# A change to a kernel

A Trainium2 kernel in Tile for eight cores. Each change is traced through the code before it is run; then its result is given, and at the end why.

## The inputs

From the reference program:

~~~python
kernel_name = 'mk_conv_preact_d2_conv_nchw512_9f81dd'
~~~

The reference program's inputs, by name, type and shape, before any split over the cores:

~~~text
x: bfloat16 [8, 512, 64, 64]
L0_conv_Wq: bfloat16 [512, 512]
L0_conv_bq: bfloat16 [512]
L0_conv_Wk: bfloat16 [512, 512]
L0_conv_bk: bfloat16 [512]
L0_conv_Wv: bfloat16 [512, 512]
L0_conv_bv: bfloat16 [512]
L1_conv_norm_g: bfloat16 [512]
L1_conv_norm_b: bfloat16 [512]
L1_conv_in_proj_w: bfloat16 [512, 128]
L1_conv_conv_w: bfloat16 [256, 4]
L1_conv_conv_b: bfloat16 [256]
L1_conv_x_proj_w: bfloat16 [40, 256]
L1_conv_dt_proj_w: bfloat16 [256, 8]
L1_conv_dt_proj_b: bfloat16 [256]
L1_conv_A_log: bfloat16 [256, 16]
L1_conv_D_param: bfloat16 [256]
L1_conv_out_proj_w: bfloat16 [128, 256]
L1_conv_proj_w: bfloat16 [512, 512]
L1_conv_proj_b: bfloat16 [512]
L1_conv_skip_scale: bfloat16 [1]
~~~

## The kernel

This version passes the check below.

~~~python
from contextlib import ExitStack
import concourse.bass as bass
import concourse.tile as tile
from concourse import mybir
from concourse.libnrt import PhysicalAddress, get_dma_mask_from_physical
from concourse.replica_groups import logical_to_physical_core_id
F = mybir.ActivationFunctionType
ALU = mybir.AluOpType
AX = mybir.AxisListType
f32 = mybir.dt.float32
bf = mybir.dt.bfloat16
ET = mybir.EngineType
N_CORES = 8
C = 512
NC4 = 4
L = 4096
TM = 1024
TB = [512, 1024, 1024, 1024, 512]
NBLK = len(TB)
T0 = [sum(TB[:i]) for i in range(NBLK)]
DH = 2
S = 16
CS = [2, 4, 6, 12]
NCS = len(CS)
GROUPS = [list(range(N_CORES))]
def input_shard_spec():
    return {"x": (("core_a", "core_b", "hbm"), None, None, None)}
def kernel(tc: tile.TileContext, ins: dict, outs: list) -> None:
    nc = tc.nc
    out = outs[0]
    with ExitStack() as ctx:
        ctx.enter_context(nc.allow_low_precision(reason="bf16 operands, fp32 accumulation"))
        ctx.enter_context(nc.allow_non_contiguous_dma(reason="small parameter columns"))
        _body(nc, tc, ins, out, ctx)
def _body(nc, tc, ins, out, ctx):
    const = ctx.enter_context(tc.tile_pool(name="const", bufs=1))
    dram = ctx.enter_context(tc.tile_pool(name="dram", bufs=1, space=bass.MemoryType.DRAM))
    psm = ctx.enter_context(tc.tile_pool(name="psm", bufs=2, space=bass.MemoryType.PSUM))
    every = [
        dram.tile([N_CORES, 128, NC4 * TB[b]], bf, name=f"every{b}", tag=f"every{b}") for b in range(NBLK)
    ]
    cc = ctx.enter_context(
        tc.collective(replica_groups=GROUPS, shared_outs=[e[:] for e in every], sems=NBLK + 1, alternate_barrier_sems=True)
    )
    ctx.enter_context(tc.manual_schedule())
    def P1(shape, dt, name):
        return const.tile(shape, dt, name=name, tag=name)
    def misc():
        return psm.tile([128, 512], f32, name="m", tag="m")
    pro = ctx.enter_context(ExitStack())
    prs = pro.enter_context(tc.tile_pool(name="pro", bufs=1))
    prp = pro.enter_context(tc.tile_pool(name="prp", bufs=1, space=bass.MemoryType.PSUM))
    def Q(shape, dt, name):
        return prs.tile(shape, dt, name=name, tag=name)
    x_sb = Q([128, NC4, L], bf, "x_sb")
    x0 = P1([128, NC4, TB[0]], bf, "x0")
    xin = ins["x"].rearrange("o (c p) h w -> p (o c) (h w)", p=128)
    for c in range(NC4):
        nc.sync.dma_start(out=x_sb[:, c], in_=xin[:, c])
    pid = nc.sync.partition_id()
    wq = Q([128, 4, 512], bf, "wq")
    wk = Q([128, 4, 512], bf, "wk")
    wv = Q([128, 4, 512], bf, "wv")
    pw = Q([128, 4, 512], bf, "pw")
    ipw = Q([128, 4, 128], bf, "ipw")
    for t_, k_ in ((wq, "L0_conv_Wq"), (wk, "L0_conv_Wk"), (wv, "L0_conv_Wv")):
        nc.sync.dma_start(out=t_[:], in_=ins[k_].rearrange("(n p) k -> p n k", p=128))
    bq_b = P1([128, 4], bf, "bq_b")
    nc.sync.dma_start(out=bq_b[:], in_=ins["L0_conv_bq"].rearrange("(n p) -> p n", p=128))
    nc.sync.dma_start(out=ipw[:], in_=ins["L1_conv_in_proj_w"].rearrange("(n p) k -> p n k", p=128))
    xpw = Q([40, 256], bf, "xpw")
    nc.sync.dma_start(out=xpw[:], in_=ins["L1_conv_x_proj_w"][:, :])
    dpw = Q([128, 2, 8], bf, "dpw")
    nc.sync.dma_start(out=dpw[:], in_=ins["L1_conv_dt_proj_w"].rearrange("(n p) k -> p n k", p=128))
    opw = Q([128, 256], bf, "opw")
    nc.sync.dma_start(out=opw[:], in_=ins["L1_conv_out_proj_w"][:, :])
    ident = P1([128, 128], bf, "ident")
    nc.gpsimd.memset(ident[:], 0.0)
    nc.gpsimd.affine_select(
        out=ident[:], in_=ident[:], compare_op=ALU.not_equal, fill=1.0,
        base=0, pattern=[[-1, 128]], channel_multiplier=1,
    )
    grp = P1([128, 128], f32, "grp")
    nc.gpsimd.memset(grp[:], 1.0 / (16.0 * L))
    g3 = grp[:].rearrange("p (a b) -> p a b", b=16)
    nc.gpsimd.affine_select(
        out=g3, in_=g3, compare_op=ALU.is_ge, fill=0.0,
        base=0, pattern=[[-16, 8], [0, 16]], channel_multiplier=1,
    )
    nc.gpsimd.affine_select(
        out=g3, in_=g3, compare_op=ALU.is_ge, fill=0.0,
        base=15, pattern=[[16, 8], [0, 16]], channel_multiplier=-1,
    )
    ones_c = P1([128, 128], bf, "ones_c")
    nc.vector.memset(ones_c[:], 1.0 / C)
    dummy = P1([128, 1], f32, "dummy")
    nc.vector.memset(dummy[:], 1.0)
    ztile = Q([128, 1024], bf, "ztile")
    nc.gpsimd.memset(ztile[:], 0.0)
    def col(name, n, src):
        raw = P1([128, n], bf, name + "_r")
        nc.sync.dma_start(out=raw[:], in_=src.rearrange("(n p) -> p n", p=128))
        o = P1([128, n], f32, name)
        return o, raw
    cols = {}
    for nm, n, k_ in (
        ("bv16", 4, "L0_conv_bv"), ("norm_g", 4, "L1_conv_norm_g"), ("norm_b", 4, "L1_conv_norm_b"),
        ("conv_b", 2, "L1_conv_conv_b"), ("dt_b", 2, "L1_conv_dt_proj_b"), ("dparam", 2, "L1_conv_D_param"),
        ("proj_b", 4, "L1_conv_proj_b"),
    ):
        cols[nm] = col(nm, n, ins[k_])
    conv_wr = P1([128, 2, 4], bf, "conv_wr")
    nc.sync.dma_start(out=conv_wr[:], in_=ins["L1_conv_conv_w"].rearrange("(n p) k -> p n k", p=128))
    alog = P1([128, 2, S], bf, "alog")
    nc.sync.dma_start(out=alog[:], in_=ins["L1_conv_A_log"].rearrange("(n p) k -> p n k", p=128))
    skip_r = P1([128, 1], bf, "skip_r")
    nc.sync.dma_start(out=skip_r[:], in_=ins["L1_conv_skip_scale"].rearrange("(a b) -> a b", b=1).broadcast_to([128, 1]))
    g_row = Q([128, 512], bf, "g_row")
    nc.sync.dma_start(out=g_row[:], in_=ins["L1_conv_norm_g"].rearrange("(a b) -> a b", a=1).broadcast_to([128, 512]))
    b_row = Q([128, 512], bf, "b_row")
    nc.sync.dma_start(out=b_row[:], in_=ins["L1_conv_norm_b"].rearrange("(a b) -> a b", a=1).broadcast_to([128, 512]))
    nc.sync.dma_start(out=pw[:], in_=ins["L1_conv_proj_w"].rearrange("(n p) k -> p n k", p=128))
    nc.sync.dma_start(out=x0[:], in_=xin[:, :, 0 : TB[0]])
    dgb = []
    for i in range(2):
        d = dram.tile([4, 128, 128 * S], bf, name=f"dgb{i}", tag=f"dgb{i}")
        for tt in range(4):
            nc.sync.dma_start(
                out=d[tt].rearrange("p (a f) -> p a f", a=2), in_=ztile[:].unsqueeze(1).broadcast_to([128, 2, 1024])
            )
        dgb.append(d)
    norm_g, norm_b, conv_b, dt_b, dparam, proj_b, bv16 = (
        cols[k_][0] for k_ in ("norm_g", "norm_b", "conv_b", "dt_b", "dparam", "proj_b", "bv16")
    )
    conv_w = P1([128, 2, 4], f32, "conv_w")
    skip_f = P1([128, 1], f32, "skip_f")
    A_neg = P1([128, 2, S], f32, "A_neg")
    skI = P1([128, 128], bf, "skI")
    dI = P1([128, 2, 128], bf, "dI")
    w_xi = P1([128, 4, 2, 128], bf, "w_xi")
    w_z = P1([128, 2, 128], bf, "w_z")
    w_xpA = P1([128, 2, 24], bf, "w_xpA")
    w_xpB = P1([128, 2, S + NCS], bf, "w_xpB")
    w_dt = P1([8, 256], bf, "w_dt")
    w_o = P1([128, 2, 128], bf, "w_o")
    w_p = P1([128, 4, 512], bf, "w_p")
    bias_o = P1([128, 4], f32, "bias_o")
    o_bf = P1([128, 4, 256], bf, "o_bf")
    r2 = P1([128, 4], f32, "r2")
    q2 = P1([128, 4], f32, "q2")
    nc.gpsimd.tensor_scalar(bv16[:], cols["bv16"][1][:], 16.0, None, ALU.mult)
    for nm in ("norm_g", "norm_b", "conv_b", "dt_b", "dparam", "proj_b"):
        nc.gpsimd.tensor_copy(cols[nm][0][:], cols[nm][1][:])
    nc.gpsimd.tensor_copy(conv_w[:], conv_wr[:])
    nc.gpsimd.tensor_copy(skip_f[:], skip_r[:])
    wc = Q([128, 4, 2, 128], bf, "wc")
    for k in range(4):
        for h in range(2):
            nc.gpsimd.tensor_scalar(wc[:, k, h], ipw[:, h], conv_w[:, h, k : k + 1], None, ALU.mult)
    nc.gpsimd.tensor_scalar(skI[:], ident[:], skip_f[:, 0:1], None, ALU.mult)
    for h in range(2):
        nc.gpsimd.tensor_scalar(dI[:, h], ident[:], dparam[:, h : h + 1], None, ALU.mult)
    pg = Q([128, 4, 512], bf, "pg")
    jb = Q([128, 4, 512], bf, "jb")
    rs = Q([128, 4], f32, "rs")
    bo = Q([128, 4], f32, "bo")
    def wtp(dst, src, rows, eng):
        ps = prp.tile([128, 1024], bf, name="wt", tag="wt", bufs=2)
        w = src[0].shape[0]
        for i, s_ in enumerate(src):
            nc.tensor.transpose(ps[:rows, i * w : (i + 1) * w], s_, ident[:w, :w])
        p = ps[:rows, : len(src) * w]
        if eng == "a":
            nc.scalar.copy(dst, p)
        else:
            nc.vector.tensor_copy(dst, p)
    xs16 = Q([128, 4, 256], f32, "xs16")
    st = Q([128, 4, 2], f32, "st")
    sqj = Q([128, L], bf, "sqj")
    xavp = [prp.tile([128, 2, 256], f32, name=f"xav{i}", tag=f"xav{i}", bufs=1) for i in range(2)]
    xsp = prp.tile([128, 2, 256], f32, name="xsp", tag="xsp", bufs=1)
    def xav_mm(c):
        v = x_sb[:, c].rearrange("p (a i w j) -> p a i w j", a=16, i=4, w=16)
        o = xavp[c // 2][:, c % 2].rearrange("p (a w) -> p a w", w=16)
        for i in range(4):
            for j in range(4):
                nc.tensor.matmul(o, ident[:], v[:, :, i, :, j], start=(i == 0 and j == 0), stop=(i == 3 and j == 3))
    def xs_mm(c):
        v = x_sb[:, c].rearrange("p (n k) -> p n k", k=16)
        for k in range(16):
            nc.tensor.matmul(xsp[:, c - 2], ident[:], v[:, :, k], start=(k == 0), stop=(k == 15))
    st3 = Q([128, 2], f32, "st3")
    HL = L // 2
    for c in range(3):
        nc.scalar.activation(sqj[:], x_sb[:, c], F.Square, accum_out=st[:, c, 1:2])
    nc.scalar.activation(sqj[:, :HL], x_sb[:, 3, :HL], F.Square, accum_out=st3[:, 0:1])
    for c in range(2):
        nc.vector.tensor_reduce(xs16[:, c], x_sb[:, c].rearrange("p (n k) -> p n k", k=16), AX.X, ALU.add)
    nc.vector.tensor_reduce(st[:, 0:2, 0], xs16[:, 0:2], AX.X, ALU.add)
    sqk = Q([128, HL], bf, "sqk")
    nc.vector.scalar_tensor_tensor(sqk[:], x_sb[:, 3, HL:], 1.0, x_sb[:, 3, HL:], ALU.mult, ALU.mult, accum_out=st3[:, 1:2])
    nc.vector.tensor_tensor(st[:, 3, 1:2], st3[:, 0:1], st3[:, 1:2], ALU.add)
    xav_mm(0)
    xav_mm(1)
    xav_mm(2)
    xs_mm(2)
    xs_mm(3)
    xav_mm(3)
    for c in (2, 3):
        nc.scalar.activation(xs16[:, c], xsp[:, c - 2], F.Copy, accum_out=st[:, c, 0:1])
    nc.scalar.activation(dummy[:], dummy[:], F.Abs_reciprocal_sqrt)
    def group_norm_coeffs(stats, r, q, nm):
        ps = misc()
        nc.tensor.matmul(ps[:, 0:8], grp[:], stats[:].rearrange("p c k -> p (c k)"), start=True, stop=True)
        mv = Q([128, 4, 2], f32, "mv" + nm)
        nc.vector.tensor_copy(mv[:].rearrange("p c k -> p (c k)"), ps[:, 0:8])
        va = Q([128, 4], f32, "va" + nm)
        nc.vector.tensor_tensor(va[:], mv[:, :, 0], mv[:, :, 0], ALU.mult)
        nc.vector.tensor_tensor(va[:], mv[:, :, 1], va[:], ALU.subtract)
        nc.vector.tensor_scalar(va[:], va[:], 0.0, 1e-5, ALU.max, ALU.add)
        nc.scalar.activation(r[:], va[:], F.Abs_reciprocal_sqrt)
        nc.vector.scalar_tensor_tensor(q[:], mv[:, :, 0], -1.0, r[:], ALU.mult, ALU.mult)
    r1 = Q([128, 4], f32, "r1")
    q1 = Q([128, 4], f32, "q1")
    group_norm_coeffs(st, r1, q1, "1")
    r1a = Q([128, 4], f32, "r1a")
    nc.vector.tensor_scalar(r1a[:], r1[:], 1.0 / 16.0, None, ALU.mult)
    q1b = Q([128, 4], f32, "q1b")
    nc.vector.tensor_scalar(q1b[:], q1[:], 16.0, None, ALU.mult)
    G = Q([128, 4, 512], bf, "G")
    for ci in range(4):
        ps = misc()
        for oi in range(4):
            nc.tensor.matmul(ps[:], wq[:, oi, ci * 128 : (ci + 1) * 128], wk[:, oi], start=(oi == 0), stop=(oi == 3))
        nc.scalar.copy(G[:, ci], ps[:])
    wkb = Q([128, 4], f32, "wkb")
    ps = misc()
    for ci in range(4):
        for oi in range(4):
            nc.tensor.matmul(ps[:, ci : ci + 1], wk[:, oi, ci * 128 : (ci + 1) * 128], bq_b[:, oi : oi + 1], start=(oi == 0), stop=(oi == 3))
    nc.scalar.copy(wkb[:], ps[:, 0:4])
    xa = Q([128, 4, 256], bf, "xa")
    xv = Q([128, 4, 256], bf, "xv")
    for c in range(NC4):
        nc.vector.tensor_scalar(xa[:, c], xavp[c // 2][:, c % 2], r1a[:, c : c + 1], q1[:, c : c + 1], ALU.mult, ALU.add)
    RT = Q([128, 4, 256], bf, "RT")
    for ci in range(4):
        ps = misc()
        for cj in range(4):
            nc.tensor.matmul(ps[:, :256], G[:, cj, ci * 128 : (ci + 1) * 128], xa[:, cj], start=(cj == 0), stop=(cj == 3))
        nc.scalar.activation(RT[:, ci], ps[:, :256], F.Identity, bias=wkb[:, ci : ci + 1])
    for c in range(NC4):
        nc.vector.tensor_scalar(xv[:, c], xs16[:, c], r1[:, c : c + 1], q1b[:, c : c + 1], ALU.mult, ALU.add)
    wvT = Q([128, 4, 512], bf, "wvT")
    for j in range(4):
        wtp(wvT[:, j], [wv[:, i, j * 128 : (j + 1) * 128] for i in range(4)], 128, "v")
    for oi in range(4):
        nc.vector.scalar_tensor_tensor(pg[:, oi], pw[:, oi], 1.0, g_row[:], ALU.mult, ALU.mult, accum_out=rs[:, oi : oi + 1])
    V = Q([128, 2, 512], bf, "V")
    AT = Q([128, 2, 256], bf, "AT")
    Ab = Q([128, 2, 256], bf, "Ab")
    isq = float(C) ** -0.5
    nc.scalar.activation(dummy[:], dummy[:], F.Exp)
    scp, mxs, es, sms = [], [], [], []
    for n in range(2):
        ps = misc()
        for ci in range(4):
            nc.tensor.matmul(ps[:, :256], RT[:, ci, n * 128 : (n + 1) * 128], xa[:, ci], start=(ci == 0), stop=(ci == 3))
        scp.append(ps)
    for n in range(2):
        mx = Q([128, 1], f32, f"mx{n}")
        nc.vector.tensor_reduce(mx[:], scp[n][:, :256], AX.X, ALU.max)
        nc.vector.tensor_scalar(mx[:], mx[:], -isq, None, ALU.mult)
        e = Q([128, 256], f32, f"e{n}")
        sm = Q([128, 1], f32, f"sm{n}")
        nc.scalar.activation(e[:], scp[n][:, :256], F.Exp, bias=mx[:, 0:1], scale=isq, accum_out=sm[:, 0:1])
        es.append(e)
        sms.append(sm)
    for n in range(2):
        nc.vector.reciprocal(sms[n][:], sms[n][:])
        nc.vector.tensor_scalar(Ab[:, n], es[n][:], sms[n][:, 0:1], None, ALU.mult)
    for oi in range(4):
        nc.vector.scalar_tensor_tensor(jb[:, oi], pw[:, oi], 1.0, b_row[:], ALU.mult, ALU.mult, accum_out=bo[:, oi : oi + 1])
    nc.vector.tensor_tensor(bias_o[:], bo[:], proj_b[:], ALU.add)
    nc.scalar.activation(A_neg[:], alog[:], F.Exp)
    nc.gpsimd.tensor_scalar(A_neg[:], A_neg[:], -1.0, None, ALU.mult)
    nc.scalar.activation(dummy[:], dummy[:], F.Abs_reciprocal_sqrt)
    for m in range(2):
        ps = prp.tile([128, 512], f32, name="wt", tag="wt", bufs=2)
        for ci in range(4):
            nc.tensor.matmul(ps[:], xv[:, ci, m * 128 : (m + 1) * 128], wvT[:, ci], start=(ci == 0), stop=(ci == 3))
        nc.scalar.copy(V[:, m], ps[:])
    for k in range(4):
        wtp(w_xi[:, k].rearrange("p h e -> p (h e)"), [wc[:, k, h] for h in range(2)], 128, "v")
    for m in range(2):
        wtp(AT[:, m], [Ab[:, n, m * 128 : (m + 1) * 128] for n in range(2)], 128, "v" if m else "a")
    st2 = Q([128, 4, 2], f32, "st2")
    so = Q([128, 4], f32, "so")
    so2 = Q([128, 4], f32, "so2")
    w1 = Q([128, 4, 256], f32, "w1")
    xs2 = Q([128, 4, 256], f32, "xs2")
    nc.vector.tensor_scalar(xs2[:], xs16[:], 2.0, None, ALU.mult)
    wtp(w_z[:].rearrange("p h e -> p (h e)"), [ipw[:, 2 + h] for h in range(2)], 128, "v")
    for h in range(2):
        ps = prp.tile([128, 1024], bf, name="wt", tag="wt", bufs=2)
        nc.tensor.transpose(ps[:, :40], xpw[:, h * 128 : (h + 1) * 128], ident[:40, :40])
        nc.vector.tensor_copy(w_xpA[:, h, 0:8], ps[:, 0:8])
        nc.vector.tensor_copy(w_xpB[:, h, 0:S], ps[:, 8:24])
        for i, s_ in enumerate(CS):
            nc.vector.tensor_copy(w_xpB[:, h, S + i : S + i + 1], ps[:, 24 + s_ : 25 + s_])
        nc.vector.tensor_copy(w_xpA[:, h, 8:24], ps[:, 24:40])
    wtp(w_dt[:], [dpw[:, h] for h in range(2)], 8, "v")
    wtp(w_o[:].rearrange("p h e -> p (h e)"), [opw[:, h * 128 : (h + 1) * 128] for h in range(2)], 128, "v")
    nc.vector.tensor_scalar(rs[:], rs[:], 1.0 / C, None, ALU.mult)
    for oi in range(4):
        nc.vector.tensor_scalar(pg[:, oi], pg[:, oi], rs[:, oi : oi + 1], None, ALU.subtract)
    for co in range(4):
        ps = misc()
        for m in range(2):
            nc.tensor.matmul(ps[:, :256], V[:, m, co * 128 : (co + 1) * 128], AT[:, m], start=(m == 0), stop=(m == 1))
        nc.scalar.activation(o_bf[:, co], ps[:, :256], F.Identity, bias=bv16[:, co : co + 1], accum_out=so[:, co : co + 1])
        nc.vector.scalar_tensor_tensor(w1[:, co], o_bf[:, co], 16.0, xs2[:, co], ALU.mult, ALU.add)
        nc.vector.scalar_tensor_tensor(w1[:, co], w1[:, co], 1.0, o_bf[:, co], ALU.mult, ALU.mult, accum_out=so2[:, co : co + 1])
    nc.vector.scalar_tensor_tensor(st2[:, :, 0], so[:], 16.0, st[:, :, 0], ALU.mult, ALU.add)
    nc.vector.tensor_tensor(st2[:, :, 1], st[:, :, 1], so2[:], ALU.add)
    group_norm_coeffs(st2, r2, q2, "2")
    for j in range(4):
        wtp(w_p[:, j], [pg[:, i, j * 128 : (j + 1) * 128] for i in range(4)], 128, "v")
    pro.close()
    _main(nc, tc, ctx, out, dict(locals()))
class _Act:
    FREE = (F.Identity, F.Copy, F.Square)
    def __init__(self, nc):
        self.nc, self.t, self.table = nc, 0.0, None
    def cost(self, out, func):
        n = 1
        for s_ in out.shape[1:]:
            n *= s_
        c = 0.19 + n * 0.00084
        if func not in self.FREE and func != self.table:
            c += 1.28
        return c
    def activation(self, out, in_, func, **kw):
        self.t += self.cost(out, func)
        if func not in self.FREE:
            self.table = func
        return self.nc.scalar.activation(out, in_, func, **kw)
    def copy(self, out, in_):
        self.t += self.cost(out, F.Copy)
        return self.nc.scalar.copy(out, in_)
def _main(nc, tc, ctx, out, g):
    sc = _Act(nc)
    x0, xin, ident, ones_c, dummy = g["x0"], g["xin"], g["ident"], g["ones_c"], g["dummy"]
    norm_g, norm_b, conv_b, dt_b = g["norm_g"], g["norm_b"], g["conv_b"], g["dt_b"]
    A_neg, skI, dI = g["A_neg"], g["skI"], g["dI"]
    w_xi, w_z, w_xpA, w_xpB, w_dt, w_o, w_p = (g[k] for k in ("w_xi", "w_z", "w_xpA", "w_xpB", "w_dt", "w_o", "w_p"))
    bias_o, o_bf, r2, q2, psm, const = (g[k] for k in ("bias_o", "o_bf", "r2", "q2", "psm", "const"))
    every, cc, pid, dgb = g["every"], g["cc"], g["pid"], g["dgb"]
    NK = NBLK * NC4
    UN = DH * S
    NU = NK * UN
    DA_BUFS = 6
    Y_LAG = 4
    CB_AHEAD = 3
    work = ctx.enter_context(tc.tile_pool(name="work", bufs=2))
    psu = ctx.enter_context(tc.tile_pool(name="psu", bufs=2, space=bass.MemoryType.PSUM))
    psy = ctx.enter_context(tc.tile_pool(name="psy", bufs=1, space=bass.MemoryType.PSUM))
    drs = ctx.enter_context(tc.tile_pool(name="drs", bufs=2, space=bass.MemoryType.DRAM))
    def misc():
        return psm.tile([128, 512], f32, name="m", tag="m")
    def miscb():
        return psm.tile([128, 1024], bf, name="mb", tag="m")
    def W(shape, dt, tag, bufs=2):
        return work.tile(shape, dt, name=tag, tag=tag, bufs=bufs)
    hstate = const.tile([128, NC4 * UN], bf, name="hstate", tag="hstate")
    dga, dgc = [], []
    ztile = W([128, TM], bf, "z", 6)
    nc.gpsimd.memset(ztile[:], 0.0)
    def dga_init():
        for i in range(2):
            d = g["dram"].tile([8, 128, 64 * S], bf, name=f"dga{i}", tag=f"dga{i}")
            for q in range(2):
                nc.sync.dma_start(
                    out=d[q * 4 : q * 4 + 4].rearrange("t p f -> p t f"), in_=ztile[:].unsqueeze(1).broadcast_to([128, 4, TM])
                )
            dga.append(d)
            e = g["dram"].tile([8, 128, 64 * NCS], bf, name=f"dgc{i}", tag=f"dgc{i}")
            nc.sync.dma_start(
                out=e[:].rearrange("t p f -> p t f"), in_=ztile[:, : 64 * NCS].unsqueeze(1).broadcast_to([128, 8, 64 * NCS])
            )
            dgc.append(e)
    dga_init()
    HS = [slice(j * 512, (j + 1) * 512) for j in range(2)]
    hooks = {}
    def at(n, f, *a):
        hooks.setdefault(n, []).append((f, a))
    def run_now(seq):
        for _, f, a in sorted(seq, key=lambda e: e[0]):
            f(*a)
    xn_t, st, ymt = {}, {}, {}
    soft = set()
    def stats_tasks(src, TL, need_mu, base, t_sq, add, first=False):
        nj = TL // 512
        b = {}
        def sq(j):
            s = W([128, NC4, 512], bf, "t4", 1)
            if first:
                for c in range(NC4):
                    nc.vector.tensor_tensor(s[:, c], src()[:, c, HS[j]], src()[:, c, HS[j]], ALU.mult)
            else:
                sc.activation(s[:], src()[:, :, HS[j]], F.Square)
            b["sq"] = s
        def pm(j):
            p = misc()
            for c in range(NC4):
                nc.tensor.matmul(p[:], ones_c[:], src()[:, c, HS[j]], start=(c == 0), stop=(c == 3))
            b["pm"] = p
        def m2(j):
            if j == 0:
                b["va"] = W([128, TM], f32, "va", 1)
                b["rstd"] = W([128, TM], bf, "rstd", 1)
                if need_mu:
                    b["mu"] = W([128, TM], bf, "mu", 1)
            sc.activation(b["va"][:, HS[j]], b["pm"][:], F.Square)
            if need_mu:
                sc.copy(b["mu"][:, HS[j]], b["pm"][:])
        def pq(j):
            p = misc()
            for c in range(NC4):
                nc.tensor.matmul(p[:], ones_c[:], b["sq"][:, c], start=(c == 0), stop=(c == 3))
            b["pq"] = p
        def va(j):
            v = b["va"][:, HS[j]]
            nc.vector.tensor_tensor(v, b["pq"][:], v, ALU.subtract)
            if j == nj - 1:
                v = b["va"][:, :TL]
                nc.vector.tensor_scalar(v, v, 0.0, 1e-5, ALU.max, ALU.add)
        def rsq():
            sc.activation(b["rstd"][:, :TL], b["va"][:, :TL], F.Abs_reciprocal_sqrt)
            if first:
                sc.activation(dummy[:], dummy[:], F.Silu)
        for j in range(nj):
            add(base + 2 * j, sq, j)
            add(base + 2 * j, pm, j)
            add(base + 2 * j + 1, m2, j)
            add(base + 2 * j + 1, pq, j)
            add(base + 2 * j + 2, va, j)
        add(max(t_sq, base + 2 * nj + 1), rsq)
        return b
    def ln_in_tasks(blk, t_h, t_st, t_sq, t_nm, add, add_rest=None):
        t0, TL = T0[blk], TB[blk]
        nj = TL // 512
        box = {}
        def xload():
            box["x"] = W([128, NC4, TL], bf, "xr", 1)
            nc.sync.dma_start(out=box["x"][:], in_=xin[:, :, t0 : t0 + TL])
        if blk == 0:
            box["x"] = x0
        else:
            add(t_h - 4, xload)
        def hp(c, j):
            if "hb" not in box:
                box["hb"] = W([128, NC4, TL], bf, "hb", 1)
            ps = misc()
            a = t0 + j * 512
            nc.tensor.matmul(ps[:], ident[:], box["x"][:, c, HS[j]], start=True, stop=False)
            ob = o_bf[:, c, a // 16 : a // 16 + 32].unsqueeze(2).broadcast_to([128, 32, 16])
            nc.tensor.matmul(ps[:].rearrange("p (a b) -> p a b", b=16), ident[:], ob, start=False, stop=True)
            box[c, j] = ps
        def ha(c, j):
            sc.activation(box["hb"][:, c, HS[j]], box.pop((c, j))[:], F.Identity, bias=q2[:, c : c + 1], scale=r2[:, c : c + 1])
        for c in range(NC4):
            for j in range(nj):
                add(t_h + c, hp, c, j)
            for j in range(nj):
                add(t_h + c + 1, ha, c, j)
        b = stats_tasks(lambda: box["hb"], TL, True, t_st, t_sq, add, add_rest is not None)
        def norm(c):
            xn = W([128, 3 + TM], bf, "xn", 6)
            if blk == 0:
                nc.vector.memset(xn[:, 0:3], 0.0)
            else:
                pT = TB[blk - 1]
                nc.vector.tensor_copy(xn[:, 0:3], xn_t[blk - 1, c][:, pT : pT + 3])
            d = box["hb"][:, c]
            nc.vector.tensor_tensor(d, d, b["mu"][:, :TL], ALU.subtract)
            nc.vector.tensor_tensor(d, d, b["rstd"][:, :TL], ALU.mult)
            xn_t[blk, c] = xn
        def xna(c):
            sc.activation(xn_t[blk, c][:, 3 : 3 + TL], box["hb"][:, c], F.Identity, bias=norm_b[:, c : c + 1], scale=norm_g[:, c : c + 1])
        for c in range(NC4):
            ad, t = (add, t_nm) if c == 0 or add_rest is None else (add_rest, 0)
            ad(t + c, norm, c)
            ad(t + c + 1, xna, c)
    def stage_a_tasks(k, w, add):
        blk, c = divmod(k, NC4)
        cur = TB[(k - 1) // NC4] if k else 512
        TL = TB[blk]
        nj = TL // 512
        wide = TL == 512
        NT = 4 if wide else 8
        dg = (dgb if wide else dga)[k % 2]
        d = {}
        st[k] = d
        ps_ = {}
        def alloc():
            d["xc"] = W([128, DH, TL], bf, "xc")
            d["zs"] = W([128, DH, TL], bf, "zs")
            d["dt"] = W([128, DH, TL], bf, "dt")
            d["dtxT"] = W([128, NT, 256], bf, "dtxT")
            d["diag"] = W([128, NT, 128 if wide else 64, S], bf, "diag")
            if not wide:
                d["dgC"] = W([128, NT, 64, NCS], bf, "dgC")
            d["cd"] = drs.tile([S, TL], bf, name="cd", tag="cd", bufs=2)
            d["xn"] = xn_t[blk, c]
        def s1p(h, j, z):
            ps = misc()
            xn = d["xn"]
            if z:
                nc.tensor.matmul(ps[:], w_z[:, h], xn[:, 3 + j * 512 : 515 + j * 512], start=True, stop=True)
            else:
                for tap in range(4):
                    nc.tensor.matmul(ps[:], w_xi[:, tap, h], xn[:, tap + j * 512 : tap + j * 512 + 512], start=(tap == 0), stop=(tap == 3))
            ps_[h, j, z] = ps
        def s1a(h, j, z):
            ps = ps_.pop((h, j, z))
            if z:
                sc.activation(d["zs"][:, h, HS[j]], ps[:], F.Silu)
            else:
                sc.activation(d["xc"][:, h, HS[j]], ps[:], F.Silu, bias=conv_b[:, h : h + 1])
        order = [(h, j, zz) for j in range(nj) for h in range(DH) for zz in range(2)]
        if k == 0:
            order = [(h, 0, zz) for zz in range(2) for h in range(DH)]
        no = len(order)
        add(w, alloc)
        add(w, s1p, *order[0])
        add(w, s1p, *order[1])
        nw = no // 2
        if k == 0:
            add(w + 1, s1a, *order[0])
            add(w + 1, s1a, *order[1])
            add(w + 1.6, s1p, *order[2])
            add(w + 1.7, s1p, *order[3])
            add(w + 1.8, s1a, *order[2])
            add(w + 2, s1a, *order[3])
        else:
            for i, o in enumerate(order):
                add(w + 1 + i // 2, s1a, *o)
                if i + 2 < no:
                    add(w + 1 + i // 2, s1p, *order[i + 2])
        def rp(j):
            if j == 0:
                d["rows"] = W([24, TL], bf, "rows", 1)
            ps = misc()
            for h in range(DH):
                nc.tensor.matmul(ps[:24], w_xpA[:, h], d["xc"][:, h, HS[j]], start=(h == 0), stop=(h == 1))
            ps_["r", j] = ps
        def ra(j):
            sc.copy(d["rows"][:, HS[j]], ps_.pop(("r", j))[:24])
        def cdd():
            nc.sync.dma_start(out=d["cd"][:], in_=d["rows"][8:24])
        def bp():
            ps = misc()
            SW = S if wide else S + NCS
            for tt in range(NT):
                for q in range(1 if wide else 2):
                    if wide:
                        sl, o = slice(tt * 128, tt * 128 + 128), ps[:, tt * SW : (tt + 1) * SW]
                    else:
                        sl, o = slice(q * 512 + tt * 64, q * 512 + tt * 64 + 64), ps[q * 64 : q * 64 + 64, tt * SW : (tt + 1) * SW]
                    for h in range(DH):
                        nc.tensor.matmul(o, d["xc"][:, h, sl], w_xpB[:, h, 0:SW], start=(h == 0), stop=(h == 1))
            ps_["b"] = ps
        def ba():
            SW = S if wide else S + NCS
            d["bT"] = W([128, NT, SW], bf, "bT", 1)
            sc.copy(d["bT"][:].rearrange("p t s -> p (t s)"), ps_.pop("b")[:, : NT * SW])
        def dgw():
            P = 128 if wide else 64
            for q in range(128 // P):
                v = dg[:, q * P : (q + 1) * P, 0:S]
                ap = [list(a) for a in v.ap]
                dst = bass.AP(v.tensor, v.offset, [[P * S + S, P], ap[0], [1, S]])
                nc.sync.dma_start(out=dst, in_=d["bT"][q * P : (q + 1) * P, :, 0:S])
                if not wide:
                    v = dgc[k % 2][:, q * P : (q + 1) * P, 0:NCS]
                    ap = [list(a) for a in v.ap]
                    dst = bass.AP(v.tensor, v.offset, [[P * NCS + NCS, P], ap[0], [1, NCS]])
                    nc.sync.dma_start(out=dst, in_=d["bT"][q * P : (q + 1) * P, :, S:])
        def dgcr():
            nc.sync.dma_start(
                out=d["dgC"][:].rearrange("p t i s -> p t (i s)"), in_=dgc[k % 2][:].rearrange("t p f -> p t f")
            )
        def dgr(tt):
            nc.sync.dma_start(out=d["diag"][:, tt], in_=dg[tt].rearrange("p (i s) -> p i s", s=S))
        def dgx(tt, eng):
            eng.tensor_tensor(
                d["diag"][:, tt], ident[:].unsqueeze(2).broadcast_to([128, 128, S]),
                d["bT"][:, tt].unsqueeze(1).broadcast_to([128, 128, S]), ALU.mult,
            )
        w2 = w + nw + 1
        if k == 0:
            w2 = w + 1.5
            add(w2, rp, 0)
            add(w2 + 0.15, ra, 0)
            add(w2 + 0.4, bp)
            add(w2 + 0.6, ba)
            add(w2 + 0.6, cdd)
            add(w2 + 0.6, dgw)
            add(w2 + 2.1, dgx, 2, nc.gpsimd)
            add(w2 + 2.1, dgx, 0, nc.vector)
            add(w2 + 2.2, dgr, 3)
        else:
            for j in range(nj):
                add(w2, rp, j)
                add(w2 + 1, ra, j)
            add(w2 + 1, bp)
            add(w2 + 2, ba)
            add(w2 + 2, cdd)
            add(w2 + 3, dgw)
            for tt in range(NT):
                add(w2 + 5 + tt, dgr, tt)
            if not wide:
                add(w2 + 9, dgcr)
        def dp(h, j):
            ps = misc()
            nc.tensor.matmul(ps[:], w_dt[:, h * 128 : (h + 1) * 128], d["rows"][0:8, HS[j]], start=True, stop=True)
            ps_["d", h, j] = ps
        def da(h, j):
            sc.activation(d["dt"][:, h, HS[j]], ps_.pop(("d", h, j))[:], F.Softplus, bias=dt_b[:, h : h + 1])
        w3 = w2 + 3
        if k == 0:
            add(w3 + 2, lambda: sc.activation(dummy[:], dummy[:], F.Exp))
            add(w3 + 5.1, dgx, 1, nc.vector)
        od = [(h, j) for h in range(DH) for j in range(nj)]
        add(w3, dp, *od[0])
        add(w3, dp, *od[1])
        for i, o in enumerate(od):
            add(w3 + 1, da, *o)
            if i + 2 < len(od):
                add(w3 + 1, dp, *od[i + 2])
        pe_ = nc.gpsimd if cur == 1024 else nc.vector
        def dx():
            d["dtx"] = W([128, DH, TL], bf, "t4", 1)
            for h in range(DH):
                pe_.tensor_tensor(d["dtx"][:, h], d["dt"][:, h], d["xc"][:, h], ALU.mult)
        def a0c():
            d["dt0"] = W([128, DH], f32, "dt0", 2)
            nc.gpsimd.tensor_copy(d["dt0"][:], d["dt"][:, :, 0])
        def a0e():
            d["a0"] = W([128, DH, S], f32, "a0", 2)
            for h in range(DH):
                sc.activation(d["a0"][:, h], A_neg[:, h], F.Exp, scale=d["dt0"][:, h : h + 1])
        def a0m():
            d["c0"] = W([128, UN], bf, "c0", 2)
            nc.gpsimd.tensor_tensor(
                d["c0"][:], d["a0"][:].rearrange("p h s -> p (h s)"), hstate[:, c * UN : (c + 1) * UN], ALU.mult
            )
        if blk > 0:
            add(w3 + 3, a0c)
            add(w3 + 5, a0e)
            add(w3 + 6, a0m)
        def tpp(tg):
            ps = miscb()
            for i in range(4):
                tt = tg * 4 + i
                for h in range(DH):
                    o = slice(i * 256 + h * 128, i * 256 + h * 128 + 128)
                    if wide:
                        nc.tensor.transpose(ps[:, o], d["dtx"][:, h, tt * 128 : tt * 128 + 128], ident[:])
                    else:
                        for q in range(2):
                            sl = d["dtx"][:, h, q * 512 + tt * 64 : q * 512 + tt * 64 + 64]
                            nc.tensor.transpose(ps[q * 64 : q * 64 + 64, o], sl, ident[:])
            ps_["t", tg] = ps
        def tpa(tg):
            sc.copy(d["dtxT"][:, tg * 4 : tg * 4 + 4].rearrange("p t d -> p (t d)"), ps_.pop(("t", tg))[:])
        w4 = w3 + (5 if k == 0 else 6 if cur == 1024 else 9 if wide else 7)
        add(w3 + (4 if k == 0 else 3 if cur == 1024 else 8 if wide else 6), dx)
        for tg in range(NT // 4):
            add(w4 + tg, tpp, tg)
            add(w4 + tg + 1, tpa, tg)
        soft.add(w3 + 1)
        return [w + 1 + i for i in range(nw)]
    def info(n):
        k, i = divmod(n, UN)
        h, s = divmod(i, S)
        return k, i, h, s, TB[k // NC4]
    def exp_u(n):
        k, i, h, s, TL = info(n)
        t = W([128, TM], f32, "dA", DA_BUFS)
        sc.activation(t[:, :TL], st[k]["dt"][:, h], F.Exp, scale=A_neg[:, h, s : s + 1])
        dA[n] = t
    def cb_u(n):
        k, i, h, s, TL = info(n)
        t = W([128, TM], bf, "cb", 6)
        nc.sync.dma_start(out=t[:, :TL], in_=st[k]["cd"][s : s + 1, :].broadcast_to([128, TL]))
        cb[n] = t
    def mm_u(n):
        k, i, h, s, TL = info(n)
        d = st[k]
        t = psu.tile([128, TM], f32, name="u", tag="u")
        hs = slice(h * 128, (h + 1) * 128)
        if TL == 512:
            for tt in range(4):
                f0 = tt == 0 and k >= NC4
                nc.tensor.matmul(t[:, tt * 128 : tt * 128 + 128], d["dtxT"][:, tt, hs], d["diag"][:, tt, :, s], start=True, stop=not f0)
                if f0:
                    nc.tensor.matmul(t[:, 0:1], ident[:], d["c0"][:, i : i + 1], start=False, stop=True)
        else:
            for tt in range(8):
                for q in range(2):
                    r = slice(q * 64, q * 64 + 64)
                    o = q * 512 + tt * 64
                    f0 = o == 0 and k >= NC4
                    nc.tensor.matmul(t[:, o : o + 64], d["dtxT"][r, tt, hs], d["diag"][r, tt, :, s], start=True, stop=not f0)
                    if f0:
                        nc.tensor.matmul(t[:, 0:1], ident[:], d["c0"][:, i : i + 1], start=False, stop=True)
        u[n] = t
    def scan_u(n):
        k, i, h, s, TL = info(n)
        blk, c = divmod(k, NC4)
        t = W([128, TM], bf, "hh", 5)
        nc.vector.tensor_tensor_scan(t[:, :TL], dA.pop(n)[:, :TL], u.pop(n)[:, :TL], 0.0, ALU.mult, ALU.add)
        hh[n] = t
    def is_c(n):
        k, i, h, s, TL = info(n)
        skip = {0: (12, 18, 20, 22, 28), 1: (12, 20), 2: (12, 20, 22, 28), 3: (12, 20)}[k % NC4]
        return TL == 1024 and s in CS and i not in skip
    def tp_c(n):
        ps = miscb()
        for tt in range(8):
            for q in range(2):
                sl = hh[n][:, q * 512 + tt * 64 : q * 512 + tt * 64 + 64]
                nc.tensor.transpose(ps[q * 64 : q * 64 + 64, tt * 128 : tt * 128 + 128], sl, ident[:])
        cps[n] = ps
    def cp_c(n):
        t = W([128, 8, 128], bf, "hT", 2)
        sc.copy(t[:].rearrange("p t d -> p (t d)"), cps.pop(n)[:])
        z[n] = t
    def z_u(n):
        k, i, h, s, TL = info(n)
        blk, c = divmod(k, NC4)
        if not is_c(n):
            t = W([128, TM], bf, "z", 6)
            nc.gpsimd.tensor_tensor(t[:, :TL], hh[n][:, :TL], cb.pop(n)[:, :TL], ALU.mult)
            z[n] = t
        if blk < NBLK - 1:
            idx = c * UN + i
            nc.gpsimd.tensor_copy(hstate[:, idx : idx + 1], hh[n][:, TL - 1 : TL])
    def y_u(n):
        k, i, h, s, TL = info(n)
        if s == 0:
            ybox[0] = psy.tile([128, TM], f32, name="y", tag="y")
        y = ybox[0]
        zz = z.pop(n)
        if is_c(n):
            for tt in range(8):
                for q in range(2):
                    r = slice(q * 64, q * 64 + 64)
                    o = q * 512 + tt * 64
                    nc.tensor.matmul(y[:, o : o + 64], zz[r, tt], st[k]["dgC"][r, tt, :, CS.index(s)], start=False, stop=False)
        for j in range(TL // 512):
            if not is_c(n):
                nc.tensor.matmul(y[:, HS[j]], ident[:], zz[:, HS[j]], start=(s == 0), stop=False)
            if s == S - 1:
                nc.tensor.matmul(y[:, HS[j]], dI[:, h], st[k]["xc"][:, h, HS[j]], start=False, stop=True)
    def ycopy(k, h):
        TL = TB[k // NC4]
        if h == 0:
            st[k]["yg"] = W([128, DH, TL], bf, "yg", 1)
        sc.copy(st[k]["yg"][:, h], ybox[0][:, :TL])
    def gate(k, h):
        v = st[k]["yg"][:, h]
        e = nc.gpsimd if TB[k // NC4] == 1024 else nc.vector
        e.tensor_tensor(v, v, st[k]["zs"][:, h], ALU.mult)
    def op_p(k, j):
        blk, c = divmod(k, NC4)
        d = st[k]
        ps = misc()
        for h in range(DH):
            nc.tensor.matmul(ps[:], w_o[:, h], d["yg"][:, h, HS[j]], start=(h == 0), stop=False)
        nc.tensor.matmul(ps[:], skI[:], d["xn"][:, 3 + j * 512 : 515 + j * 512], start=False, stop=True)
        d["op", j] = ps
    def op_a(k, j):
        blk, c = divmod(k, NC4)
        if c == 0 and j == 0:
            ymt[blk] = W([128, NC4, TB[blk]], bf, "ym", 1)
        sc.copy(ymt[blk][:, c, HS[j]], st[k].pop(("op", j))[:])
    def final_tasks(blk, t_st, t_sq, t_nm, t_pr, t_send, t_out, add, pieces, sp=1):
        t0, TL = T0[blk], TB[blk]
        nj = TL // 512
        box = {}
        b = stats_tasks(lambda: ymt[blk], TL, False, t_st, t_sq, add)
        def norm(c):
            v = ymt[blk][:, c]
            nc.vector.tensor_tensor(v, v, b["rstd"][:, :TL], ALU.mult)
        for c in range(NC4):
            add(t_nm + c // 2, norm, c)
        def xload():
            box["x"] = W([128, NC4, TL], bf, "xr", 1)
            nc.sync.dma_start(out=box["x"][:], in_=xin[:, :, t0 : t0 + TL])
        add(t_pr - 5, xload)
        def pp(o, j):
            if "osb" not in box:
                box["osb"] = W([128, NC4, TL], bf, "hb", 1)
            ym = ymt[blk]
            a = t0 + j * 512
            ps = misc()
            for c in range(NC4):
                nc.tensor.matmul(ps[:], w_p[:, c, o * 128 : (o + 1) * 128], ym[:, c, HS[j]], start=(c == 0), stop=False)
            nc.tensor.matmul(ps[:], ident[:], box["x"][:, o, HS[j]], start=False, stop=False)
            ob = o_bf[:, o, a // 16 : a // 16 + 32].unsqueeze(2).broadcast_to([128, 32, 16])
            nc.tensor.matmul(ps[:].rearrange("p (a b) -> p a b", b=16), ident[:], ob, start=False, stop=True)
            box[o, j] = ps
        def pa(o, j):
            sc.activation(box["osb"][:, o, HS[j]], box.pop((o, j))[:], F.Identity, bias=bias_o[:, o : o + 1])
        i = 0
        for o in range(NC4):
            for j in range(nj):
                t = t_pr + (sp[i] if isinstance(sp, tuple) else i * sp)
                add(t, pp, o, j)
                add(t + 1, pa, o, j)
                i += 1
        od = out.rearrange("r (c p) h w -> r c p (h w)", p=128)
        def send(pi, c0, c1):
            osb = box["osb"]
            recv = cc.sems[blk + pi]
            cols = slice(c0 * TL, c1 * TL)
            for arm in tc.SwitchCoreId([ET.Pool], n=128):
                rank = arm.logical % N_CORES
                root = logical_to_physical_core_id(arm.logical - rank)
                pa_ = PhysicalAddress.from_phys(root)
                cc.remote_dma(
                    every[blk][rank][:, cols], osb[:, c0:c1].rearrange("p c t -> p (c t)"), remote_sem=recv,
                    pid=pa_.pnc, routing_id=pa_.rid, dma_engine_mask=get_dma_mask_from_physical(arm.pa.phys, root),
                )
                if rank == 0:
                    inc = 0
                    for r in range(N_CORES):
                        src = logical_to_physical_core_id(arm.logical + r)
                        inc += bin(get_dma_mask_from_physical(src, root)).count("1")
                    cc.wait_inc(recv, inc, acquire=[every[blk][r][:, cols] for r in range(N_CORES)])
        def put(rc):
            with tc.If(pid == 0):
                for r, c0, c1 in rc:
                    nc.sync.dma_start(
                        out=od[r, c0:c1, :, t0 : t0 + TL].rearrange("c p t -> p c t"),
                        in_=every[blk][r][:, c0 * TL : c1 * TL].rearrange("p (c t) -> p c t", t=TL),
                    )
        if pieces == 1:
            add(t_send, send, 0, 0, NC4)
            allp = [(r, c, c + 1) for r in range(N_CORES) for c in range(NC4)]
            for i in range(0, 32, 2):
                add(t_out + 3 * (i // 2), put, allp[i : i + 2])
        else:
            h = NC4 // pieces
            for p in range(pieces):
                add(t_pr + nj * h * (p + 1), send, p, p * h, (p + 1) * h)
            for p in range(pieces):
                add(t_send + p, put, [(r, p * h, (p + 1) * h) for r in range(N_CORES)])
    dA, cb, u, hh, z, cps, ybox = {}, {}, {}, {}, {}, {}, [None]
    pre = []
    ln_in_tasks(0, 0, 5, 9, 11, lambda n, f, *a: pre.append((n, f, a)), at)
    stage_a_tasks(0, 20, lambda n, f, *a: pre.append((n, f, a)))
    run_now(pre)
    noexp = set()
    SIL = 12
    for k in range(NK):
        blk, c = divmod(k, NC4)
        o = k * UN
        nj = TB[(k - 1) // NC4] // 512
        if k > 0:
            at(o + 6, gate, k - 1, 1)
            for j in range(nj):
                at(o + 8, op_p, k - 1, j)
                at(o + 9, op_a, k - 1, j)
        at(o + 21, gate, k, 0)
        if c == 0 and blk > 0:
            if TB[blk] == 512:
                final_tasks(blk - 1, o + 9, o + 12, o + 14, o + 16, o + UN + 2, o + UN + 8, at, 1, 2)
            else:
                final_tasks(blk - 1, o + 9, o + 14, o + 15, o + 17, o + UN + 2, o + UN + 8, at, 1, (0, 2, 4, 5, 7, 8, 11, 13))
        if c == 2 and blk + 1 < NBLK:
            ln_in_tasks(blk + 1, o + 23, o + 28, o + 33, o + 34, at)
        if k + 1 < NK:
            noexp.update(stage_a_tasks(k + 1, o + SIL, at))
    for n in range(CB_AHEAD):
        cb_u(n)
    mm_u(0)
    ex = 0
    yn = 0
    fin = {}
    slot_end = 0.0
    sc.t = 0.0
    for n in range(NU + Y_LAG + 2):
        TL = info(min(n, NU - 1))[4]
        dur = 2.25 if TL == 1024 else 1.18
        slot_end = max(slot_end, fin.get(n, 0.0)) + dur
        sc.t = max(sc.t, slot_end - dur)
        if n + 1 < NU:
            mm_u(n + 1)
        while yn <= n - Y_LAG and yn <= NU:
            if yn % S == 0 and yn > 0 and ybox[0] is not None:
                kk, ii = divmod(yn - 1, UN)
                ycopy(kk, ii // S)
                ybox[0] = None
                break
            if yn == NU:
                break
            y_u(yn)
            yn += 1
        for f, a in hooks.pop(n, []):
            f(*a)
        if n > 0 and n - 1 < NU and is_c(n - 1):
            tp_c(n - 1)
        if n > 1 and n - 2 < NU and is_c(n - 2):
            cp_c(n - 2)
        while ex < NU and ex < n + DA_BUFS and (n not in noexp or ex <= n):
            c = 0.19 + TB[ex // UN // NC4] * 0.00084 + (0 if sc.table == F.Exp else 1.28)
            near = any(n + a in noexp or n + a in soft for a in (1, 2, 3))
            if n > 0 and ex > n + 1 and sc.t + c > slot_end + (1.5 if near else 0.5):
                break
            exp_u(ex)
            fin[ex] = sc.t
            ex += 1
        if n < NU:
            if n + CB_AHEAD < NU and not is_c(n + CB_AHEAD):
                cb_u(n + CB_AHEAD)
            scan_u(n)
            z_u(n)
            hh.pop(n - 2, None)
    assert not hooks, sorted(hooks)
    post = []
    def padd(n, f, *a):
        post.append((n, f, a))
    k = NK - 1
    padd(0, gate, k, 1)
    for j in range(TB[-1] // 512):
        padd(1, op_p, k, j)
        padd(2, op_a, k, j)
    final_tasks(NBLK - 1, 3, 7, 9, 11, 20, 21, padd, 2)
    run_now(post)
~~~

## The check

Each version is built for the chip and then run in the instruction-level simulator with its race detector on. The run must end, and the outputs must be finite and agree with the reference within bounds. A version can fail by a data race, a semaphore race, a deadlock, NaN or inf, wrong values, a read of memory that it has not written, or a refusal by the build. The simulator fills memory that was never written with NaN and refuses most reads of bytes that still belong to an earlier tile. Tile gives a tile its slot at its first write; tiles of one tag take their slots in the order in which the code first writes them, while other ready work may be reordered; a deadlock over slots is found when the kernel is built. The race detector takes semaphore waits and drains, with what follows from them, as order. Queue order serves between TensorE's matmuls and transposes, except in the row-tile case below; on another engine it does not order a compute instruction's write after an earlier compute instruction's read, whatever the distance. It also counts as data races, when nothing orders them, two engines on one PSUM bank and 32-partition quadrant, reads included; two matmuls from different row tiles of one tiling mode into one bank and quadrant; and two Pool instructions in which different Q7 cores both read or both write the same 16 partitions, the cores being counted from each operand's start partition. A wait on an engine's compute instruction covers its earlier compute instructions. Most reads of SBUF or PSUM bytes last written under another tensor's name are refused, padding included.

## Change 1, to the kernel above

~~~diff
--- before.py
+++ after.py
@@ -628,7 +628,7 @@
             ps_["d", h, j] = ps
         def da(h, j):
             sc.activation(d["dt"][:, h, HS[j]], ps_.pop(("d", h, j))[:], F.Softplus, bias=dt_b[:, h : h + 1])
-        w3 = w2 + 3
+        w3 = w2 + (3 if cur == 512 else 5)
         if k == 0:
             add(w3 + 2, lambda: sc.activation(dummy[:], dummy[:], F.Exp))
             add(w3 + 5.1, dgx, 1, nc.vector)
@@ -882,7 +882,7 @@
             else:
                 final_tasks(blk - 1, o + 9, o + 14, o + 15, o + 17, o + UN + 2, o + UN + 8, at, 1, (0, 2, 4, 5, 7, 8, 11, 13))
         if c == 2 and blk + 1 < NBLK:
-            ln_in_tasks(blk + 1, o + 23, o + 28, o + 33, o + 34, at)
+            ln_in_tasks(blk + 1, o + (24 if TB[blk] == 1024 else 23), o + (30 if TB[blk] == 1024 else 28), o + 35, o + 36, at)
         if k + 1 < NK:
             noexp.update(stage_a_tasks(k + 1, o + SIL, at))
     for n in range(CB_AHEAD):
~~~

### Trace

1. Hunk 1, `w3 = w2 + (3 if cur == 512 else 5)`: for stage_a with k=5..16 (cur is 1024), it moves dp, da, dx, a0c/a0e/a0m, tpp, tpa and the `soft` mark two slots later. It touches PSUM tag "m" (2 slots), "t4" (1 slot), dt, dtxT and c0. Hunk 2, `ln_in_tasks(...)`: in 1024 blocks t_h goes 23→24 and t_st 28→30. In every block t_sq goes 33→35 and t_nm 34→36. It touches "xr", "hb", "t4", "va", "mu", "rstd", "xn" and "m".

2. New slots for TL=1024, with o = 32(k-1) and w=o+12: nw=4, w2=o+17, w3=o+22. So dp is at o+22 and o+23, da at o+23, a0c and dx at o+25, a0e at o+27, a0m at o+28, tpp(0) at o+28, tpa(0) and tpp(1) at o+29, tpa(1) at o+30. For k=16 (TL=512): w2=o+15, w3=o+20, da o+21, dx o+23, tpp o+26, tpa o+27, a0m o+26. All keys are integers below the end, so `assert not hooks` holds.

3. Do consumers still follow? `mm_u(n + 1)` for unit o+32 is emitted at n=o+31, after tpa(1) at o+30 and a0m at o+28. `ex < n + DA_BUFS` lets exp_u(o+32) come no earlier than n=o+27, after da at o+23. The cd, diag and dgC loads hang on w2 and did not move. A read ahead of its writer is excluded.

4. a0m reads hstate columns of the next c. These were written three windows back, and are rewritten only from n=o+32 by z_u. Emission order is right, and Tile adds the waits.

5. "t4" has one slot, shared by dtx and sq. In a c==2 window dtx is written at o+25 and last read by tpp(1) at o+29; sq(0) is now at o+30, sq(1) at o+32. With t_st left at 28, sq(0) would have been emitted before tpp had read dtx; the 30 avoids that. In blk 0 (kc=2) dx is at o+26 and tpp at o+27, with sq still at o+28. Final_tasks uses t4 at o+9..o+12 of c==0, far from dx at o+25.

6. Tag "m" in a c==2 window. At o+22 there are dp0, dp1; at o+23 the order is da0, dp2, da1, dp3, da2, da3, so none is live. hp pairs start at o+24; each later slot runs both ha before the next hp pair. At o+28 ha(3) frees both, then tpp(0). At o+29 tpa(0), tpp(1). At o+30 pm(0) comes beside tpp(1), two live, then tpa(1). At o+31 m2, pq; at o+32 va(0), sq(1), pm(1); at o+33 m2, pq; at o+34 va(1). Transposes by tp_c: 20, 22 and 28 are skipped for c==2, and 18 is finished at o+20. From o+22 on, never three live.

7. Tag "m" at c==0 (kc=4, 8, 12): pp at 17, 19, 21, 22, 24, 25, 28, 30. At o+22 the list is pa2, pp3, dp0, dp1: three live. Is that a cycle? dp1 waits for pa3, the first "m" reader in hooks o+23. ScalarE work before it is exp_u, whose dA slot needs only scans up to n-1, with matmuls already emitted; ycopy is at n=o+20, and c==0 skips 20 and 22. Nothing ahead of pa3 needs PE work after dp1, so it only stalls. At o+28 pp6 and tpp(0), at o+30 pp7 and tpp(1): two each.

8. At c==1 and c==3, tp_c(22) runs at o+23 after every da; tp_c(28) at o+29 makes two with tpp(1), and tpa(1) at o+30 precedes its cp_c. For k=16, dp0 and dp1 at o+20 meet the tile of tp_c(18). dp1 waits for cp_c(18) at the end of o+20, behind a ycopy whose y_u was emitted in o+19 and earlier. No cycle.

9. LN tail: the last va is at o+34, rsq at max(o+35, base+5)=o+35, norm o+36..39, xna o+37..40. Stage_a of the next block allocates at o+44 and reads xn[c=0] there. "xn" with six slots: norm(3) reuses the tile of (blk,1), last read by op_p at o+8 and the halo copy of norm(1). "hb" is free since send at 34 of the c==0 window; it is held to o+40, and the next osb write comes at o+82. "xr" loads at o+20, after final's last pp.

10. xna(3) now precedes op_p at slot 8 of the following window; op_p's second tile can wait for cp_c(6) there, behind xna(3), which needs only norm(3) one slot earlier. That ends without a loop.

11. No operand, shape, size or semaphore changes; `noexp` is the same and `soft` only steers the exp order. The riskiest access is sq(0) in the t4 slot, closed by tpp(1) one slot earlier. The forecast is a pass; slot deadlock is the leftover risk.

Verdict before the run: it passes the check (chance of passing: 90 in 100).

### Result

The version passed the check.

## Why change 1 passed

A near version deadlocked:

~~~text
concourse.bass_interp.DeadlockException: Deadlock detected!
Tile m_6902 (needed by I-6903, InstMatmult from kernel.py::627) is waiting for a slot of tag 'm' (without tag= or offset=, a tile's tag is its name) of pool 'psm' (bufs=2); all of that tag's slots are held by m_6894, m_6897.
Tile cb_7111 (needed by I-7112, InstDMACopy from kernel.py::697) is waiting for a slot of tag 'cb' (without tag= or offset=, a tile's tag is its name) of pool 'work' (bufs=6); all of that tag's slots are held by cb_6866, cb_6909, cb_6945, cb_6986, cb_7025, cb_7060.
If the tiles on a line above must be live at the same time, raise bufs= for their tag or give some of them another tag.
[cut]
~~~

From that version to this one:

~~~diff
--- before.py
+++ after.py
@@ -883,5 +883,5 @@
                 final_tasks(blk - 1, o + 9, o + 14, o + 15, o + 17, o + UN + 2, o + UN + 8, at, 1, (0, 2, 4, 5, 7, 8, 11, 13))
         if c == 2 and blk + 1 < NBLK:
-            ln_in_tasks(blk + 1, o + 23, o + (30 if TB[blk] == 1024 else 28), o + 35, o + 36, at)
+            ln_in_tasks(blk + 1, o + (24 if TB[blk] == 1024 else 23), o + (30 if TB[blk] == 1024 else 28), o + 35, o + 36, at)
         if k + 1 < NK:
             noexp.update(stage_a_tasks(k + 1, o + SIL, at))
~~~

The tight place is tag "m" (two slots) in a 1024 block's c == 2 window. Hunk 1 of the change puts dp0 and dp1 at o+22 and every da at o+23, where dp2 and dp3 are also written. ln_in_tasks is registered before stage_a_tasks, so its hooks at one key run first. With `t_h` at o+23, hp(0,0) and hp(0,1) come ahead of da0 and take the slots that da0 and da1 free. dp2 then needs a slot that only ha releases. ha is at o+24, behind da2 on ScalarE, and da2 needs dp2: a cycle.

The near version's message fits: m_6902, needed by matmul I-6903, waits while m_6894 and m_6897 hold both slots. The header of hunk 1 puts `ps_["d", h, j] = ps` on line 628, so line 627 is the matmul in dp; by the hook order above, the waiting tile is dp2 and the holders are the two hp tiles. The cb line is likely a consequence.

`24 if TB[blk] == 1024 else 23` lets all da finish first. The 23 is safe in block 0: there cur is 512, so w3 is o+18 and da runs at o+19. The stated Tile rule, tiles of one tag first written in code order, puts the hp tiles ahead of dp2; the cycle follows from the code, with `tc.manual_schedule()` holding ScalarE to da2 before ha as written. The deadlock is found at build, so there is no program for a chip.

The trace in hindsight. The forecast was right. Step 6 decided it: the o+23 list `da0, dp2, da1, dp3, da2, da3` has no hp in it, and "hp pairs start" at o+24. It did not say that 23 would break; that is the line which matters most, while step 11 named `sq(0) in the t4 slot` as the riskiest access.

Step 9, "the next osb write comes at o+82", holds for blocks 0 to 2; from block 3 it is o+81, since the final there starts `pp` at o+16 of its window. The conclusion stands.

Step 7 gives eight `pp` for kc=4, 8 and 12, but at kc=4 the final is that of block 0, where `nj` is 1: it has only the four at 17, 19, 21 and 22, and no pp6 or pp7 beside tpp. The three live tiles at o+22 are there all the same. Step 9's last va at o+34 is that of blocks 1 and 2; in blocks 0 and 3 it is at o+32. Neither slip changes the forecast.

The pass settles the deadlock doubts of steps 7, 8 and 10 for the build. No step rested on left-out lines.

To carry over. When tasks are shifted between slots that share a small PSUM tag, list the first writes and the releasing reads in hook registration order for every slot, and check that no later group takes a slot between a producer pair and the reads that an earlier group still needs.
